# Latent self-attention, cross-attention and top-2 expert layer with layer norms

A Trainium2 kernel in raw Bass, and a series of changes to it. Each change is traced through the code, then its result is given.

The kernel runs raw per-engine programs in two blocks, with semaphores to order the engines. The first block loads the projection and cross-attention weights, fills buffers and folds the cross-attention weights. In the second, every engine loops over B = 4 batches: the q and k projections go through DRAM scratch into `qs`, `kas` and `kbs`, attention and cross-attention follow, and Pool scatters the rows `x2` and `x2b` into `xs` by the offsets in `slots`. After the batches, NB = 72 blocks of 128 sorted rows pass through the experts with buffers of depth DEEP = 4, and Pool scatters each result `yb` into `sums`. The two contributions for each row are then added, normalised and stored to `out`.

## The inputs

The reference program's inputs, by name, type and shape:

~~~text
x: float32 [4, 1024, 256]
ctx_1024: float32 [4, 77, 256]
mask_BxSxS2_bk1: bool [4, 1024, 77]
L0_attn_W_kv_down: float32 [256, 128]
L0_attn_W_k_up: float32 [128, 256]
L0_attn_W_v_up: float32 [128, 256]
L0_attn_W_q: float32 [256, 256]
L0_attn_W_q_rope: float32 [256, 32]
L0_attn_W_k_rope: float32 [128, 32]
L0_attn_W_o: float32 [256, 256]
L0_xattn_q_w: float32 [256, 256]
L0_xattn_q_b: float32 [256]
L0_xattn_k_w: float32 [256, 256]
L0_xattn_k_b: float32 [256]
L0_xattn_v_w: float32 [256, 256]
L0_xattn_v_b: float32 [256]
L0_ffn_Wr: float32 [8, 256]
L0_ffn_w1: float32 [8, 256, 512]
L0_ffn_w3: float32 [8, 256, 512]
L0_ffn_w2: float32 [8, 512, 256]
~~~

## The kernel

This version passes the check below. Parts that the changes do not touch are left out, as marked.

~~~python
from contextlib import ExitStack
import numpy as np
import concourse.bass as bass
from concourse import mybir
F32 = mybir.dt.float32
F32R = mybir.dt.float32r
BF16 = mybir.dt.bfloat16
U32 = mybir.dt.uint32
U8 = mybir.dt.uint8
ALU = mybir.AluOpType
ACT = mybir.ActivationFunctionType
AX = mybir.AxisListType
P = 128
B, T, D = 4, 1024, 256
NT = T // P
NH, HD, DR, DC = 16, 16, 32, 128
NS, NSP = 77, 96
E = 8
HG = 4
NG = NH // HG
F = 512
NB = 2 * B * T // P + E
CAP = B * T + P
ROWS = E * CAP + E * P
W_ROW = D + 2
KROWS = 2 * (HD + DR)
ATT_SCALE = 1.0 / float(np.sqrt(HD + DR))
X_SCALE = 1.0 / 16.0
EPS = 1e-5
MASKED = -1e9 / X_SCALE
CAUSAL = -1e30
HALF = T // 2
W_KV, W_Q, W_QR, W_KU, W_VU, W_KR, W_O = 0, 256, 768, 896, 1152, 1408, 1472
W_COLS = 1984
PROJ = ([("x", c, h) for h in range(2) for c in range(2)] + [("ckv", 0, h) for h in range(2)]
        + [("q", c, h) for c in range(2) for h in range(2)] + [("k", c, h) for c in range(2) for h in range(2)]
        + [("qr", 0, h) for h in range(2)] + [("kr", 0, h) for h in range(2)] + [("v", 0, j) for j in range(4)])
N_PROJ = len(PROJ)
N_SPLIT = 14
RING = 6
# ... lines 41 to 44 left out
N_PV = len(S2_STEPS)
class Steps:
    def __init__(self, eng, sem, base, per):
        self.eng, self.sem, self.base, self.per, self.n = eng, sem, base, per, 0
    def __call__(self, ins):
        ins.then_inc(self.sem, 1)
        self.n += 1
        self.eng.wait_ge(self.sem, self.base * self.per + self.n)
def layer(nc, x, ctxT, mask, w_all, kwT, qw, vwT, qb, kb, vb, wrT, w1, w3, w2, ident, causal_q, causal_k, before,
          numbers, filling, rope, out):
    ctx = ExitStack()
    with ctx:
        top = [16512]
        def at(name, shape, dt, offset=None):
            size = int(np.prod(shape[1:])) * mybir.dt.size(dt)
            if offset is None:
                offset = top[0]
                top[0] += (size + 63) // 64 * 64
            return nc.alloc_sbuf_tensor_at(name, shape, dt, offset=offset)
        def region(size):
            top[0] += size
            return top[0] - size
        def sem(name):
            return ctx.enter_context(nc.semaphore(name))
        idf = at("idf", [P, P], F32)
        cst_b = at("cst_b", [P, 3, P], BF16)
        idb, mask_q, mask_k = cst_b[:, 0, :], cst_b[:, 1, :], cst_b[:, 2, :]
        mark = at("mark", [P, 1], F32)
        nhalf = at("nhalf", [P, NT], F32)
        taken = at("taken", [P, E], F32)
        one = at("one", [P, P], F32)
        num = at("num", [P, NB], F32)
        kept = top[0]
        cs = at("cs", [2 * DR, T], F32)
        wh = at("wh", [P, W_COLS], F32R)
        wl = at("wl", [P, W_COLS], F32R)
        m_all = at("m_all", [P, 2, B, NSP], F32)
        brow = at("brow", [P, B, NSP], F32)
        vall = at("vall", [NSP, B, D], F32)
        wr = at("wr", [P, 2, NSP], F32)
        vaug = at("vaug", [P, NT, NH, HD + 1], F32)
        nmax = at("nmax", [P, HG * NT], F32)
        nmaxT = at("nmaxT", [HG * NT, P], F32R)
        xa = at("xa", [P, NT, D], F32)
        ckh = at("ckh", [P, T], F32R)
        ckl = at("ckl", [P, T], F32R)
# ... lines 91 to 151 left out
        ps = ctx.enter_context(nc.psum_tensor("ps", [P, 8, 512], F32))
        scr_q = nc.dram_tensor("scr_q", [B, 2, D, T], F32)
        scr_k = nc.dram_tensor("scr_k", [B, 2, D, T], F32)
        sums = nc.dram_tensor("sums", [2 * B * T + 2 * E * P, D], F32)
        xs = nc.dram_tensor("xs", [ROWS, W_ROW], F32)
# ... lines 157 to 161 left out
        with nc.Block() as block:
            @block.sync
            def _(sp):
                sp.dma_start(w_in[:, :], w_all).then_inc(s_w, 16)
                sp.dma_start(idf[:, :], ident).then_inc(s_c, 16)
                sp.dma_start(cst_f[:, 0, :], causal_q).then_inc(s_c, 16)
                sp.dma_start(cst_f[:, 1, :], causal_k).then_inc(s_c, 16)
                sp.dma_start(cs[:, :], rope).then_inc(s_c, 16)
                sp.dma_start(bef[:, :], before).then_inc(s_c, 16)
                sp.dma_start(num[:, :], numbers[:, 0:NB]).then_inc(s_c, 16)
                sp.dma_start(exp_at[:, :], numbers[:, NB:NB + E]).then_inc(s_c, 16)
                sp.dma_start(ids[:, :], numbers[:, NB + E:]).then_inc(s_c, 16)
                sp.wait_ge(s_init, 1)
                sp.dma_start(wr[:, :, 0:E], wrT.rearrange("(c p) e -> p c e", p=P)).then_inc(s_c, 16)
            @block.scalar
            def _(act):
                act.dma_start(cxT[:, :, :], ctxT.rearrange("(c p) n -> p c n", p=P)).then_inc(s_cx, 16)
                act.dma_start(kw_s[:, :, :], kwT.rearrange("(c p) n -> p c n", p=P)).then_inc(s_cx, 16)
                act.dma_start(qw_s[:, :, :], qw.rearrange("(c p) n -> p c n", p=P)).then_inc(s_cx, 16)
                act.dma_start(vw_s[:, :, :], vwT.rearrange("(c p) n -> p c n", p=P)).then_inc(s_cx, 16)
                act.dma_start(bias_s[:, 0:2], qb).then_inc(s_cx, 16)
                act.dma_start(bias_s[:, 2:4], kb).then_inc(s_cx, 16)
                act.dma_start(vb_b[:, :], vb.rearrange("(o n) -> o n", o=1).to_broadcast([P, D])).then_inc(s_cx, 16)
                act.wait_ge(s_w, 16)
                act.activation(wh[:, :], w_in[:, :], ACT.Copy).then_inc(s_wh, 1)
            @block.gpsimd
            def _(pool):
                pool.dma_start(xs[E * CAP:ROWS], filling[E * P:]).then_inc(s_sc, 16)
                pool.memset(wr[:, :, :], 0.0).then_inc(s_init, 1)
                pool.memset(m_all[:, :, :, :], 0.0).then_inc(s_init, 1)
                pool.memset(vall[:, :, :], 0.0).then_inc(s_init, 1)
                pool.memset(vaug[:, :, :, HD:HD + 1], 1.0).then_inc(s_init, 1)
                pool.memset(px[:, :, :], 0.0).then_inc(s_init, 1)
                pool.memset(one[:, :], 1.0).then_inc(s_init, 1)
                pool.memset(taken[:, :], 0.0).then_inc(s_init, 1)
                pool.memset(nhalf[:, :], -0.5).then_inc(s_init, 1)
                pool.wait_ge(s_init, 8)
                pool.memset(kas[KROWS:KROWS + 1, :, :, :].bitcast(F32), 1.0).then_inc(s_init, 1)
            @block.vector
            def _(dve):
                dve.memset(ps[:, 6:8, :], 0.0).then_inc(s_wl, 1)
                dve.wait_ge(s_c, 144)
                dve.tensor_copy(cst_b[:, 0, :], idf[:, :]).then_inc(s_wl, 1)
                dve.tensor_copy(cst_b[:, 1:3, :], cst_f[:, :, :]).then_inc(s_wl, 1)
                dve.wait_ge(s_cx, 112)
                for c in range(2):
                    dve.tensor_copy(qb_b[:, c, :], bias_s[:, c:c + 1].to_broadcast([P, P])).then_inc(s_qbb, 1)
                dve.wait_ge(s_wh, 1)
                dve.tensor_tensor(wl[:, :], w_in[:, :], wh[:, :].bitcast(F32), ALU.subtract).then_inc(s_wl, 1)
                dve.wait_ge(s_init, 9)
                for c in range(2):
                    dve.wait_ge(s_xk, c + 1)
                    dve.tensor_scalar(kxT[:, c, :], ps[:, c, 0:B * NS], bias_s[:, 2 + c:3 + c], None,
                                      ALU.add).then_inc(s_xk_read, 1)
                for b in range(B):
                    dve.wait_ge(s_xk, 3 + b)
                    dve.tensor_tensor(vall[0:NS, b, :], ps[0:NS, 2 + b, 0:D], vb_b[0:NS, :],
                                      ALU.add).then_inc(s_xm_read, 1)
                for c in range(2):
                    dve.wait_ge(s_xm, c + 1)
                    dve.tensor_copy(m_all[:, c, :, 0:NS],
                                    ps[:, c, 0:B * NS].rearrange("p (b n) -> p b n", b=B)).then_inc(s_xm_read, 1)
                dve.wait_ge(s_xm, 3)
                dve.tensor_copy(brow[:, :, 0:NS],
                                ps[:, 2, 0:B * NS].rearrange("p (b n) -> p b n", b=B)).then_inc(s_xm_read, 1)
            @block.tensor
            def _(pe):
                pe.wait_ge(s_cx, 112)
                for c in range(2):
                    for m in range(2):
                        ins = pe.matmul(ps[:, c, 0:B * NS], kw_s[:, m, c * P:(c + 1) * P], cxT[:, m, :],
                                        start=m == 0, stop=m == 1)
                    ins.then_inc(s_xk, 1)
                for b in range(B):
                    for m in range(2):
                        ins = pe.matmul(ps[0:NS, 2 + b, 0:D], cxT[:, m, b * NS:(b + 1) * NS], vw_s[:, m, :],
                                        start=m == 0, stop=m == 1)
                    ins.then_inc(s_xk, 1)
                pe.wait_ge(s_xk_read, 2)
                for c in range(2):
                    for q in range(2):
                        ins = pe.matmul(ps[:, c, 0:B * NS], qw_s[:, q, c * P:(c + 1) * P], kxT[:, q, :],
                                        start=q == 0, stop=q == 1)
                    ins.then_inc(s_xm, 1)
                pe.wait_ge(s_qbb, 2)
                pe.wait_ge(s_xm_read, 1)
                for q in range(2):
                    ins = pe.matmul(ps[:, 2, 0:B * NS], qb_b[:, q, :], kxT[:, q, :], start=q == 0, stop=q == 1)
                ins.then_inc(s_xm, 1)
# ... lines 251 to 257 left out
        s_mx = sem("max_rows_placed")
        s_s2, s_exp, s_pv = sem("scores_ready"), sem("probs_ready"), sem("probs_used")
        s_oT = sem("heads_out_copied")
        s_xr, s_mk = sem("residual_loaded"), sem("mask_loaded")
        s_t1, s_t1r = sem("attn_turned"), sem("attn_normed")
        s_t2, s_t2h, s_t2l = sem("attnT_ready"), sem("attnT_high"), sem("attnT_low")
        s_t3, s_t3r = sem("y_ready"), sem("y_added")
        s_ve1, s_pow1, s_ln1 = sem("var1_ready"), sem("rstd1_ready"), sem("x1_ready")
        s_t4, s_t4r = sem("x1T_ready"), sem("x1T_copied")
        s_t5, s_t5r, s_sh = sem("xscores_ready"), sem("xscores_read"), sem("xscores_shifted")
        s_xe = sem("xprobs_ready")
        s_t6, s_t6r = sem("xprobsT_ready"), sem("xprobsT_copied")
        s_t7, s_t7r = sem("xy_ready"), sem("xy_added")
        s_ve2, s_pow2, s_ln2 = sem("var2_ready"), sem("rstd2_ready"), sem("x2_ready")
        s_t8, s_t8r = sem("x2T_ready"), sem("x2T_copied")
        s_t9, s_t9r, s_le, s_lex = sem("logits_ready"), sem("logits_read"), sem("logits_shifted"), sem("logits_exp")
        s_stat, s_agg = sem("stats_ready"), sem("mean_var_ready")
        s_x2b, s_meta, s_oh, s_cnt = sem("second_rows_copied"), sem("gates_placed"), sem("onehots_ready"), sem("counts_ready")
        s_left = sem("rows_left")
        s_cr, s_slot = sem("counts_read"), sem("slots_ready")
        s_dve = sem("dve_step")
        DVE_STEPS = 4 * 2 + 1 + NT + 5 + 9 + 4 + 1 + 1 + 4 + 1
        def s1_at(g, n):
            return g * N_S1 + n
        def ring(i):
            return ps[:, i % RING, :]
        DEEP = 4
        assert r1 - kept >= 4 * 2 * E * 2 * F and kas_at == r1 + 32768 and qs_at == r1 + 65536
        w13h = at("w13h", [P, E, 2, 2, F], F32R, kept)
        w13l = at("w13l", [P, E, 2, 2, F], F32R, r1)
        w2s = at("w2s", [P, E, F // P, D], F32, qs_at)
        top[0] = kbs_at
        xb = at("xb", [P, DEEP, W_ROW], F32)
        cmp_ = at("cmp_", [P, 2, NB, E], F32, top[0])
        own = at("own", [P, 5, NB], F32, top[0] + 2 * NB * E * 4)
        sil = at("sil", [P, 2, F], F32)
        hid = at("hid", [P, 2, F], F32)
# ... lines 295 to 307 left out
        NQ, QT = 8, B * NT // 8
# ... lines 309 to 331 left out
        s_out = sem("out_saved")
        def over(n, k):
            return n > k if isinstance(n, int) else True
        def last(n):
            return isinstance(n, int) and n == NB - 1
        def over_blocks(eng, steps):
            for n in range(3):
                steps(n, n, 0)
            with eng.Fori(0, (NB - DEEP) // DEEP) as m:
                for k in range(3, 3 + DEEP):
                    steps(DEEP * m + k, k % DEEP, m + k // DEEP)
            steps(NB - 1, DEEP - 1, NB // DEEP - 1)
        def row0(eng, n):
            return eng.value_load(first[0:1, n:n + 1] if isinstance(n, int) else first[0:1, bass.ds(n, 1)],
                                  min_val=0, max_val=ROWS - P)
        with nc.Block() as block:
            @block.gpsimd
            def _(pool):
                pool.dma_start(xa[:, :, :], x[0].rearrange("(t p) d -> p t d", p=P)).then_inc(s_x, 16)
                with pool.Fori(0, B) as b:
                    pool.wait_ge(s_sc, b * 2 * NT * 16 + 16)
                    pool.tensor_tensor(mark[:, :], nhalf[:, 0:1], nhalf[:, 0:1], ALU.mult).then_inc(s_left, 1)
                    pool.wait_ge(s_ve1, b + 1)
                    pool.tensor_tensor(rstd[:, 0, :], ve[:, 0, :], nhalf[:, :], ALU.pow).then_inc(s_pow1, 1)
                    pool.wait_ge(s_pr, b * N_PROJ + 4)
                    pool.dma_start(xa[:, :, :], x[bass.ds((b + 1) % B, 1)].rearrange("o (t p) d -> p (o t) d", p=P)).then_inc(s_x, 16)
                    pool.wait_ge(s_ve2, b + 1)
                    pool.tensor_tensor(rstd[:, 1, :], ve[:, 1, :], nhalf[:, :], ALU.pow).then_inc(s_pow2, 1)
                    pool.wait_ge(s_meta, b * 2 + 2)
                    pool.wait_ge(s_x2b, b + 1)
                    pool.wait_ge(s_slot, b * 2 + 2)
                    pool.wait_ge(s_init, 9)
                    for t in range(NT):
                        for k, rows in enumerate((x2, x2b)):
                            pool.indirect_dma_start(
                                out=xs[:, :], out_offset=bass.IndirectOffsetOnAxis(slots[:, k, t:t + 1], 0),
                                in_=rows[:, t, :], in_offset=None).then_inc(s_sc, 16)
                def send(n, d, uses):
                    pool.wait_ge(s_yc, n + 1)
                    pool.wait_ge(s_own, 1)
                    pool.indirect_dma_start(out=sums[:, :], out_offset=bass.IndirectOffsetOnAxis(ib[:, d, :], 0),
                                            in_=yb[:, d, :], in_offset=None).then_inc(s_ys[d], 16)
                over_blocks(pool, send)
                for q in range(NQ):
                    pool.wait_ge(s_zv, q + 1)
                    pool.tensor_tensor(zrs[:, q, :], zve[:, q, :], nhalf[:, 0:QT], ALU.pow).then_inc(s_zp, 1)
            @block.sync
            def _(sp):
                def load_heads(b, g, h):
                    p, cols = g % 2, slice(h * HALF, (h + 1) * HALF)
                    for scr, dst, parts in ((scr_q, qs, (0, 1)), (scr_k, kas, (0, 0))):
                        for r, part in enumerate(parts):
                            src = scr[bass.ds(b, 1), part, g * HG * HD:(g + 1) * HG * HD, cols]
                            sp.dma_start(dst[r * HD:(r + 1) * HD, p, :, cols].bitcast(F32),
                                         src.rearrange("o (h r) n -> r (o h) n", r=HD)).then_inc(s_qk[p][h], 16)
                def load_klow(b, g, h):
                    cols = slice(h * HALF, (h + 1) * HALF)
                    for r in range(2):
                        src = scr_k[bass.ds(b, 1), 1, g * HG * HD:(g + 1) * HG * HD, cols]
                        sp.dma_start(kbs[r * HD:(r + 1) * HD, :, cols].bitcast(F32),
                                     src.rearrange("o (h r) n -> r (o h) n", r=HD)).then_inc(s_kb[h], 16)
                def place_rope(dst, part, sem_):
                    for h in range(2):
                        cols = slice(h * HALF, (h + 1) * HALF)
                        for k in range(2):
                            src = rs[:, part + (k if part == 0 else 0), cols].bitcast(F32)
                            sp.dma_start(dst[DR + k * DR:2 * DR + k * DR, :, cols].bitcast(F32),
                                         src.rearrange("p (o n) -> p o n", o=1).to_broadcast([DR, HG, HALF])
                                         ).then_inc(sem_[h], 16)
                with sp.Fori(0, B) as b:
                    for m in range(8):
                        name, c, h = PROJ[6 + m]
                        sp.wait_ge(s_pl, b * N_SPLIT + 7 + m)
                        dst = (scr_q if name == "q" else scr_k)[bass.ds(b, 1), :, c * P:(c + 1) * P, h * HALF:(h + 1) * HALF]
                        sp.dma_start(dst.rearrange("o s p n -> p (o s) n"), stg[:, m % 4, :, :].bitcast(F32)
                                     ).then_inc(s_stg[m % 4], 16)
                    for s in s_stg:
                        sp.wait_ge(s, b * 32 + 32)
                    sp.wait_ge(s_left, b + 1)
                    for h in range(2):
                        load_heads(b, 0, h)
                    sp.wait_ge(s_rs, b * 4 + 4)
                    place_rope(qs[:, 0], 0, s_qk[0])
                    place_rope(kas[:, 0], 2, s_qk[0])
                    for h in range(2):
                        load_klow(b, 0, h)
                    place_rope(kbs, 3, s_kb)
                    for h in range(2):
                        load_heads(b, 1, h)
                    place_rope(qs[:, 1], 0, s_qk[1])
                    place_rope(kas[:, 1], 2, s_qk[1])
                    for g in range(NG):
                        sp.wait_ge(s_s1r, b * NG * N_S1 + s1_at(g + 1, 0))
                        sp.dma_start(qs[KROWS:KROWS + 1, g % 2, :, :].bitcast(F32),
                                     nmaxT[:, :].bitcast(F32)).then_inc(s_mx, 16)
                        if g >= 1:
                            for h in range(2):
                                sp.wait_ge(s_s2, (b * NG + g - 1) * N_S2 + (8 * HG if h == 0 else N_S2))
                                load_klow(b, g, h)
                                if g + 1 < NG:
                                    load_heads(b, g + 1, h)
                    sp.wait_ge(s_s2, (b + 1) * NG * N_S2)
                    sp.dma_start(xr[:, :, :], x[bass.ds(b, 1)].rearrange("o (t p) d -> p (o t) d", p=P)).then_inc(s_xr, 16)
                    sp.dma_start(mk[:, :, :], mask[bass.ds(b, 1)].rearrange("o (t p) n -> p (o t) n", p=P)).then_inc(s_mk, 16)
                for e in range(E):
                    if e == 0:
                        sp.wait_ge(s_pv, B * NG * N_PV)
                    for k, w in enumerate((w1, w3)):
                        sp.dma_start(w13l[:, e, k, :, :].bitcast(F32), w[e].rearrange("(c p) f -> p c f", p=P)
                                     ).then_inc(s_wst[2 * e + k], 16)
                sp.wait_ge(s_took, 1)
                for e in range(E):
                    n_e = sp.value_load(cnti[0:1, 2, e:e + 1].bitcast(U32), min_val=0, max_val=B * T)
                    sp.dma_start(xs[bass.ds(n_e + e * CAP, P)], filling[e * P:(e + 1) * P]).then_inc(s_pad, 16)
                sp.wait_ge(s_own, 1)
                sp.wait_ge(s_pad, 16 * E)
                sp.wait_ge(s_sc, B * 2 * NT * 16 + 16)
                def fetch(n, d):
                    if over(n, 3):
                        sp.wait_ge(s_xt, n - 3)
                        sp.wait_ge(s_mt, n - 3)
                        sp.wait_ge(s_xhf, n - 3)
                    sp.wait_ge(s_own, 1)
                    sp.dma_start(xb[:, d, :], xs[bass.ds(row0(sp, n), P)]).then_inc(s_xb[d], 16)
                for n in range(DEEP):
                    fetch(n, n)
                for e in range(E):
                    sp.dma_start(w2s[:, e, :, :], w2[e].rearrange("(c p) d -> p c d", p=P)).then_inc(s_w2, 16)
                with sp.Fori(1, NB // DEEP) as m:
                    for d in range(DEEP):
                        fetch(DEEP * m + d, d)
                for d in range(DEEP):
                    sp.wait_ge(s_ys[d], NB // DEEP * 16)
                sp.wait_ge(s_y, NB)
                for q in range(NQ):
                    sp.dma_start(z[:, q, :, :], sums[q * QT * P:(q + 1) * QT * P].rearrange("(t p) d -> p t d", p=P)
                                 ).then_inc(s_z[q], 16)
                for q in range(NQ):
                    sp.wait_ge(s_zn, (q + 1) * QT)
                    t0 = q * QT
                    sp.dma_start(out[t0 // NT, t0 % NT * P:(t0 % NT + QT) * P].rearrange("(t p) d -> p t d", p=P),
                                 z[:, q, :, :]).then_inc(s_out, 16)
                sp.wait_ge(s_out, NQ * 16)
            @block.tensor
            def _(pe):
                def products(outp, terms, last=True, first=True):
                    for n, (a, w) in enumerate(terms):
                        ins = pe.matmul(outp, a, w, start=first and n == 0, stop=last and n == len(terms) - 1)
                    return ins
                def parts(ah, al, bh, bl):
                    return [(ah, bh), (al, bh), (ah, bl)]
                def wsl(o, n):
                    return wh[:, o:o + n], wl[:, o:o + n]
                def s1_unit(b, g, n):
                    slot = (s1_at(g, n) % 2) * 2
                    if s1_at(g, n) >= 2:
                        pe.wait_ge(s_s1r, b * NG * N_S1 + s1_at(g, n) - 1)
                    if n < N_S1 - 1:
                        i, h = S1_UNITS[n]
                        for bank in range((i * P) // HALF + 1):
                            k0, k1 = bank * HALF, min((bank + 1) * HALF, (i + 1) * P)
# ... lines 493 to 499 left out
                    else:
                        pe.wait_ge(s_s1r, b * NG * N_S1 + s1_at(g, n))
                        pe.transpose(ps[0:HG * NT, slot, 0:P], nmax[:, :], idf[:, :]).then_inc(s_s1, 1)
                def s2_unit(b, g, u, h):
# ... lines 504 to 507 left out
                    if n >= 2:
                        pe.wait_ge(s_exp, b * NG * N_S2 + n - 1)
                    diag = q0 == j * P
                    pe.matmul(o, kas[:, g % 2, h, j * P:(j + 1) * P], qs[:, g % 2, h, q0:q1], start=True, stop=False)
# ... lines 512 to 516 left out
                def pv_step(b, g, u):
                    j, c = S2_STEPS[u]
                    q0, q1 = max(j * P, c * HALF), (c + 1) * HALF
                    if u == 0 and g > 0:
                        pe.wait_ge(s_oT, b * NG + g)
                    pe.wait_ge(s_exp, (b * NG + g) * N_S2 + (u + 1) * HG)
                    last = S2_STEPS.index((3, 0)) if c == 0 else N_PV - 1
                    for h in range(HG):
                        ins = pe.matmul(ps[h * 32:h * 32 + HD + 1, 6 + c, q0 - c * HALF:HALF],
                                        vaug[:, j, g * HG + h, :], pT[:, u % 3, h, 0:q1 - q0],
                                        start=j == 0, stop=u == last, tile_position=(0, h * 32))
                    ins.then_inc(s_pv, 1)
                with pe.Fori(0, B) as b:
                    freed = {"v": (s_vc, 4), "qr": (s_rr, 4), "kr": (s_rr, 4)}
# ... lines 531 to 571 left out
                    def heads_here(g, h):
                        p, k = g % 2, g // 2
                        pe.wait_ge(s_qk[p][h], b * 192 + (128 if k == 0 else 192))
                    def klow_here(g, h):
                        pe.wait_ge(s_kb[h], b * 160 + 64 + 32 * g)
# ... lines 577 to 581 left out
                    for g in range(NG):
                        pe.wait_ge(s_mx, (b * NG + g + 1) * 16)
                        klow_here(g, 0)
                        done = 0
# ... lines 586 to 601 left out
                        assert g + 1 == NG or done == N_S1
                    pe.wait_ge(s_oT, b * NG + NG)
                    for t in range(NT + 1):
                        if t < NT:
# ... lines 606 to 626 left out
                    def turn(src, ready, done_sem, copied):
                        for t in range(NT):
                            pe.wait_ge(ready, b * NT + t + 1)
                            if t >= 2:
                                pe.wait_ge(copied, b * NT + t - 1)
                            for c in range(2):
                                ins = pe.transpose(ps[:, t % 2, c * P:(c + 1) * P], src[:, t, c * P:(c + 1) * P], idf[:, :])
                            ins.then_inc(done_sem, 1)
# ... lines 635 to 667 left out
                    pe.wait_ge(s_cr, b * 2 + 2)
                pe.wait_ge(s_own, 1)
                def turn_rows(n, d, uses):
                    p = d % 2
                    pe.wait_ge(s_xb[d], (uses + 1) * 16)
                    for c in range(2):
                        ins = pe.transpose(ps[:, p, c * P:(c + 1) * P], xb[:, d, c * P:(c + 1) * P], idf[:, :])
                    ins.then_inc(s_xt, 1)
                def expert(n):
                    return pe.value_load(owner[0:1, n:n + 1] if isinstance(n, int) else owner[0:1, bass.ds(n, 1)],
                                         min_val=0, max_val=E - 1)
                def wide(w, e, *at_):
                    return w[(slice(None), bass.ds(e, 1)) + at_ + (slice(None),)].rearrange("p o f -> p (o f)")
                def y_block(n, p, e):
                    pe.wait_ge(s_hc, n + 1)
                    if over(n, 0):
                        pe.wait_ge(s_yc, n)
                    else:
                        pe.wait_ge(s_w2, E * 16)
                    for c in range(F // P):
                        ins = pe.matmul(ps[:, 7, 0:D], hidT[:, p, c, :], wide(w2s, e, c), start=c == 0, stop=c == F // P - 1)
                    ins.then_inc(s_y, 1)
                def block_steps(n, d, uses):
                    p = d % 2
                    e = expert(n)
# ... lines 693 to 713 left out
            def _(act):
                with act.Fori(0, B) as b:
                    def high(unit, dst):
                        act.wait_ge(s_pr, b * N_PROJ + unit + 1)
                        act.activation(dst, ring(unit), ACT.Copy).then_inc(s_ph, 1)
# ... lines 719 to 733 left out
                    for g in range(NG):
                        for u, (j, c) in enumerate(S2_STEPS):
                            n_q = (c + 1) * HALF - max(j * P, c * HALF)
                            if g * N_PV + u >= 3:
                                act.wait_ge(s_pv, b * NG * N_PV + g * N_PV + u - 2)
                            for h in range(HG):
                                n = g * N_S2 + u * HG + h
                                act.wait_ge(s_s2, b * NG * N_S2 + n + 1)
                                act.activation(pT[:, u % 3, h, 0:n_q], ps[:, 4 + n % 2, 0:n_q], ACT.Exp,
                                               scale=ATT_SCALE).then_inc(s_exp, 1)
                        act.wait_ge(s_pv, (b * NG + g + 1) * N_PV)
                        act.activation(oT[:, g, :], ps[:, 6:8, :].rearrange("p c n -> p (c n)"), ACT.Copy).then_inc(s_oT, 1)
                    for t in range(NT):
# ... lines 747 to 751 left out
                    def copies(ready, dst, done_sem):
                        for t in range(NT):
                            act.wait_ge(ready, b * NT + t + 1)
                            act.activation(dst[:, :, t, :], ps[:, t % 2, 0:D].rearrange("p (c n) -> p c n", c=2),
                                           ACT.Copy).then_inc(done_sem, 1)
# ... lines 757 to 769 left out
                for n in range(2 * E):
                    act.wait_ge(s_wst[n], 16)
                    act.activation(w13h[:, n // 2, n % 2, :, :], w13l[:, n // 2, n % 2, :, :].bitcast(F32),
                                   ACT.Copy).then_inc(s_wsh, 1)
                def high(n, p):
                    act.wait_ge(s_xt, n + 1)
                    if over(n, 1):
                        act.wait_ge(s_h3, n - 1)
                    act.activation(xbh[:, p, :, :], ps[:, p, 0:D].rearrange("p (c n) -> p c n", c=2), ACT.Copy).then_inc(s_xh, 1)
                def block_steps(n, d, uses):
                    p = d % 2
                    if not last(n):
# ... lines 782 to 786 left out
                    if over(n, 1):
                        act.wait_ge(s_yc, n - 1)
                    act.activation(xhf[:, p, :], xb[:, d, 0:D], ACT.Copy, scale=0.5).then_inc(s_xhf, 1)
                    act.wait_ge(s_ht, n + 1)
                    if over(n, 1):
                        act.wait_ge(s_y, n - 1)
                    act.activation(hidT[:, p, :, :], ps[:, 6, :].rearrange("p (c n) -> p c n", c=F // P), ACT.Copy).then_inc(s_hc, 1)
                high(0, 0)
                over_blocks(act, block_steps)
                for d in range(DEEP):
                    act.wait_ge(s_ys[d], NB // DEEP * 16)
                act.wait_ge(s_y, NB)
                for q in range(NQ):
                    act.dma_start(z2[:, q, :, :], sums[B * T + q * QT * P:B * T + (q + 1) * QT * P].rearrange(
                        "(t p) d -> p t d", p=P)).then_inc(s_z2[q], 16)
                for q in range(NQ):
                    act.wait_ge(s_zb, q + 1)
                    for t in range(QT):
                        act.activation(z[:, q, t, :], z[:, q, t, :], ACT.Identity, bias=zbi[:, q, t:t + 1],
                                       scale=zrs[:, q, t:t + 1]).then_inc(s_zn, 1)
            @block.vector
            def _(dve):
                with dve.Fori(0, B) as b:
                    step = Steps(dve, s_dve, b, DVE_STEPS)
                    def low(s, unit, dst, high_):
                        dve.wait_ge(s_ph, b * N_SPLIT + s + 1)
                        dve.tensor_tensor(dst, ring(unit), high_.bitcast(F32), ALU.subtract).then_inc(s_pl, 1)
# ... lines 814 to 834 left out
                    for g in range(NG):
                        for n in range(N_S1):
                            slot = (s1_at(g, n) % 2) * 2
                            dve.wait_ge(s_s1, b * NG * N_S1 + s1_at(g, n) + 1)
                            if n < N_S1 - 1:
                                i, h = S1_UNITS[n]
# ... lines 841 to 844 left out
                            else:
                                if g > 0:
                                    dve.wait_ge(s_mx, (b * NG + g) * 16)
                                dve.tensor_copy(nmaxT[:, :], ps[0:HG * NT, slot, 0:P]).then_inc(s_s1r, 1)
                    dve.wait_ge(s_xr, b * 16 + 16)
# ... lines 850 to 852 left out
                    def stats(k, t, src):
                        if t > 0:
                            dve.wait_ge(s_stat, b * 2 * NT + k * NT + t)
                        dve.bn_stats(st[:, k, t, :], src).then_inc(s_stat, 1)
                        if t > 0:
                            dve.bn_aggr(mv[:, k, t - 1, :], st[:, k, t - 1, :]).then_inc(s_agg, 1)
                    for t in range(NT + 1):
                        if t < NT:
# ... lines 861 to 863 left out
                            dve.tensor_tensor(att[:, t, :].rearrange("p (h d) -> p h d", h=NH), po[:, :, 0:HD],
                                              rden[:, t % 2, :].rearrange("p (h o) -> p h o", o=1).to_broadcast([P, NH, HD]),
                                              ALU.mult).then_inc(s_t1r, 1)
                        if t >= 1:
                            u = t - 1
# ... lines 869 to 875 left out
                    def norm(k, buf, s_ve, s_pow, s_ln):
                        def add_eps(t0, t1, n):
                            dve.wait_ge(s_agg, b * 2 * NT + k * NT + n)
                            return dve.tensor_scalar(ve[:, k, t0:t1], mv[:, k, t0:t1, 1], EPS, None, ALU.add)
                        dve.wait_ge(s_stat, b * 2 * NT + (k + 1) * NT)
                        add_eps(0, NT - 1, NT - 1)
                        dve.bn_aggr(mv[:, k, NT - 1, :], st[:, k, NT - 1, :]).then_inc(s_agg, 1)
                        add_eps(NT - 1, NT, NT).then_inc(s_ve, 1)
                        dve.wait_ge(s_pow, b + 1)
                        for t in range(NT):
                            dve.tensor_scalar(buf[:, t, 0:D], buf[:, t, 0:D], mv[:, k, t, 0:1], rstd[:, k, t:t + 1],
                                              ALU.subtract, ALU.mult).then_inc(s_ln, 1)
                    norm(0, x1, s_ve1, s_pow1, s_ln1)
                    for hf in range(2):
# ... lines 890 to 905 left out
                    for t in range(NT):
                        dve.wait_ge(s_t7, b * NT + t + 1)
                        dve.scalar_tensor_tensor(x2[:, t, 0:D], ps[:, 6 + t % 2, 0:D], sx[:, 2, t:t + 1], x1[:, t, :],
                                                 ALU.mult, ALU.add).then_inc(s_t7r, 1)
                        dve.wait_ge(s_t7r, b * NT + t + 1)
                        stats(1, t, x2[:, t, 0:D])
# ... lines 912 to 926 left out
                    def spread(buf, j):
                        return sl[:, j, :].rearrange("p (t o) -> p t o", o=1)[:, buf, :]
                    def probs(hf):
                        return dve.tensor_tensor(lg[:, 2, hf, :], lg[:, 1, hf, :], spread(hf, 2).to_broadcast([P, NT // 2, E]), ALU.mult)
                    def find(call, hf):
                        for t in range(hf.start, hf.stop):
                            ins = call(t)
                        return ins
                    def best(t):
                        return dve.max(top8[:, t, :], lg[:, 2, t, :])
                    def where(t):
                        return dve.max_index(idx8[:, t, :], top8[:, t, :], lg[:, 2, t, :])
                    def both(hf):
                        return dve.tensor_tensor(sl[:, 3, hf], top8[:, hf, 0], top8[:, hf, 1], ALU.add)
# ... lines 941 to 953 left out
                    for k, rows in enumerate((x2, x2b)):
                        dve.tensor_tensor(rows[:, :, D:D + 1], top8[:, :, k:k + 1], g_of, ALU.mult)
                        dve.tensor_scalar(rows[:, :, D + 1], ids[:, :], float(k * B * T), None, ALU.add).then_inc(s_meta, 1)
                    step(dve.tensor_copy(picks[:, :, :], idx8[:, :, 0:2]))
                    for k in range(2):
# ... lines 959 to 981 left out
                def step(ins):
                    n_step[0] += 1
                    ins.then_inc(s_rstep, 1)
                    dve.wait_ge(s_rstep, n_step[0])
                dve.tensor_copy(cnti[:, 2, :], taken[:, :]).then_inc(s_took, 1)
                step(dve.tensor_scalar(cnti[:, 0, :], taken[:, :], float(P - 1), None, ALU.add))
                step(dve.tensor_scalar(cnti[:, 1, :], cnti[:, 0, :], 7, None, ALU.logical_shift_right))
# ... lines 989 to 998 left out
                step(dve.tensor_tensor(first[:, :], own[:, 3, :], own[:, 4, :], ALU.add))
                dve.tensor_scalar(owner[:, :], own[:, 0, :], float(E - 1), None, ALU.min).then_inc(s_own, 1)
                for n in range(2 * E):
                    e, k = n // 2, n % 2
# ... lines 1003 to 1005 left out
                def low(n, p):
                    dve.wait_ge(s_xh, n + 1)
                    dve.tensor_tensor(xbl[:, p, :, :], ps[:, p, 0:D].rearrange("p (c n) -> p c n", c=2),
                                      xbh[:, p, :, :].bitcast(F32), ALU.subtract).then_inc(s_xl, 1)
                def gate(n, d, uses):
                    p = d % 2
                    dve.wait_ge(s_si, n + 1)
                    dve.wait_ge(s_h3, n + 1)
                    if over(n, 1):
                        dve.wait_ge(s_ht, n - 1)
                    dve.tensor_tensor(hid[:, p, :], ps[:, 4 + p, :], sil[:, p, :], ALU.mult).then_inc(s_hd, 1)
                    if over(n, 3):
                        dve.wait_ge(s_ys[d], uses * 16)
                    dve.tensor_copy(gb[:, d, :], xb[:, d, D:D + 1])
                    dve.tensor_copy(ib[:, d, :], xb[:, d, D + 1:D + 2]).then_inc(s_mt, 1)
                def y_out(n, d):
                    dve.wait_ge(s_y, n + 1)
                    dve.wait_ge(s_mt, n + 1)
                    dve.wait_ge(s_xhf, n + 1)
                    dve.scalar_tensor_tensor(yb[:, d, :], ps[:, 7, 0:D], gb[:, d, :], xhf[:, d % 2, :],
                                             ALU.mult, ALU.add).then_inc(s_yc, 1)
                def block_steps(n, d, uses):
                    if not last(n):
                        low(n + 1, (d + 1) % 2)
                    gate(n, d, uses)
                    if over(n, 0):
                        y_out(n - 1, (d - 1) % DEEP)
# ... lines 1033 to 1035 left out
                def shift(q):
                    dve.wait_ge(s_zp, q + 1)
                    dve.scalar_tensor_tensor(zbi[:, q, :], zmv[:, q, :, 0], -1.0, zrs[:, q, :],
                                             ALU.mult, ALU.mult).then_inc(s_zb, 1)
                for q in range(NQ):
                    dve.wait_ge(s_z[q], 16)
                    dve.wait_ge(s_z2[q], 16)
                    dve.tensor_tensor(z[:, q, :, :], z[:, q, :, :], z2[:, q, :, :], ALU.add).then_inc(s_za, 1)
# ... lines 1044 to 1054 left out
def rope_tables():
    inv = (np.float32(1.0) / np.power(np.float32(10000.0), np.arange(0, DR, 2, dtype=np.float32) / np.float32(DR))).astype(np.float32)
    ang = np.outer(np.arange(T, dtype=np.float32), inv).astype(np.float32)
    c, s = np.cos(ang).astype(np.float32).T, np.sin(ang).astype(np.float32).T
    return np.ascontiguousarray(np.concatenate([c, c, -s, s], 0))
def chunks(w):
    return np.concatenate([w[i:i + P] for i in range(0, w.shape[0], P)], 1)
def kernel(**inputs):
# ... lines 1063 to 1067 left out
    numbers = np.tile(np.concatenate([np.arange(NB), np.arange(E) * CAP, np.zeros(NT)]).astype(np.float32), (P, 1))
# ... lines 1069 to 1086 left out
    args = {k: nc.dram_tensor(k, v.shape, mybir.dt.from_np(v.dtype), kind="ExternalInput").ap() for k, v in arrays.items()}
    args["out"] = nc.dram_tensor("out", (B, T, D), F32, kind="ExternalOutput").ap()
# ... lines 1089 to 1092 left out
~~~

## The check

Each version is built for the chip and then run in the instruction-level simulator with its race detector on. The run must end, and the outputs must be finite and agree with the reference within bounds. A version can fail by a data race (a PSUM bank conflict among them), a semaphore race, a deadlock, NaN or inf, wrong values, a read of memory that it has not written, or a refusal by the build. The simulator fills memory that was never written with NaN and refuses most reads of bytes that still belong to an earlier tile.

## Change 1, to the kernel above

This one passes the check and is taken as given; a later change starts from it.

~~~diff
--- before.py
+++ after.py
@@ -69,7 +69,7 @@
         idf = at("idf", [P, P], F32)
         cst_b = at("cst_b", [P, 3, P], BF16)
         idb, mask_q, mask_k = cst_b[:, 0, :], cst_b[:, 1, :], cst_b[:, 2, :]
-        mark = at("mark", [P, 1], F32)
+        mark = at("mark", [P, 2], F32)
         nhalf = at("nhalf", [P, NT], F32)
         taken = at("taken", [P, E], F32)
         one = at("one", [P, P], F32)
@@ -273,7 +273,7 @@
         s_t9, s_t9r, s_le, s_lex = sem("logits_ready"), sem("logits_read"), sem("logits_shifted"), sem("logits_exp")
         s_stat, s_agg = sem("stats_ready"), sem("mean_var_ready")
         s_x2b, s_meta, s_oh, s_cnt = sem("second_rows_copied"), sem("gates_placed"), sem("onehots_ready"), sem("counts_ready")
-        s_left = sem("rows_left")
+        s_left, s_held = sem("rows_left"), sem("wait_before_scatter_met")
         s_cr, s_slot = sem("counts_read"), sem("slots_ready")
         s_dve = sem("dve_step")
         DVE_STEPS = 4 * 2 + 1 + NT + 5 + 9 + 4 + 1 + 1 + 4 + 1
@@ -350,7 +350,7 @@
                 pool.dma_start(xa[:, :, :], x[0].rearrange("(t p) d -> p t d", p=P)).then_inc(s_x, 16)
                 with pool.Fori(0, B) as b:
                     pool.wait_ge(s_sc, b * 2 * NT * 16 + 16)
-                    pool.tensor_tensor(mark[:, :], nhalf[:, 0:1], nhalf[:, 0:1], ALU.mult).then_inc(s_left, 1)
+                    pool.tensor_tensor(mark[:, 0:1], nhalf[:, 0:1], nhalf[:, 0:1], ALU.mult).then_inc(s_left, 1)
                     pool.wait_ge(s_ve1, b + 1)
                     pool.tensor_tensor(rstd[:, 0, :], ve[:, 0, :], nhalf[:, :], ALU.pow).then_inc(s_pow1, 1)
                     pool.wait_ge(s_pr, b * N_PROJ + 4)
@@ -360,15 +360,16 @@
                     pool.wait_ge(s_meta, b * 2 + 2)
                     pool.wait_ge(s_x2b, b + 1)
                     pool.wait_ge(s_slot, b * 2 + 2)
-                    pool.wait_ge(s_init, 9)
+                    pool.tensor_tensor(mark[:, 1:2], nhalf[:, 0:1], nhalf[:, 0:1], ALU.mult).then_inc(s_held, 1)
                     for t in range(NT):
                         for k, rows in enumerate((x2, x2b)):
                             pool.indirect_dma_start(
                                 out=xs[:, :], out_offset=bass.IndirectOffsetOnAxis(slots[:, k, t:t + 1], 0),
                                 in_=rows[:, t, :], in_offset=None).then_inc(s_sc, 16)
                 def send(n, d, uses):
+                    pool.wait_ge(s_held, B + n)
                     pool.wait_ge(s_yc, n + 1)
-                    pool.wait_ge(s_own, 1)
+                    pool.tensor_tensor(mark[:, 1:2], nhalf[:, 0:1], nhalf[:, 0:1], ALU.mult).then_inc(s_held, 1)
                     pool.indirect_dma_start(out=sums[:, :], out_offset=bass.IndirectOffsetOnAxis(ib[:, d, :], 0),
                                             in_=yb[:, d, :], in_offset=None).then_inc(s_ys[d], 16)
                 over_blocks(pool, send)
@@ -407,7 +408,6 @@
                                      ).then_inc(s_stg[m % 4], 16)
                     for s in s_stg:
                         sp.wait_ge(s, b * 32 + 32)
-                    sp.wait_ge(s_left, b + 1)
                     for h in range(2):
                         load_heads(b, 0, h)
                     sp.wait_ge(s_rs, b * 4 + 4)
@@ -416,6 +416,7 @@
                     for h in range(2):
                         load_klow(b, 0, h)
                     place_rope(kbs, 3, s_kb)
+                    sp.wait_ge(s_left, b + 1)
                     for h in range(2):
                         load_heads(b, 1, h)
                     place_rope(qs[:, 1], 0, s_qk[1])
~~~

## Change 2, to the kernel above

~~~diff
--- before.py
+++ after.py
@@ -360,7 +360,7 @@
                     pool.wait_ge(s_meta, b * 2 + 2)
                     pool.wait_ge(s_x2b, b + 1)
                     pool.wait_ge(s_slot, b * 2 + 2)
-                    pool.wait_ge(s_init, 9)
+                    pool.wait_ge(s_init, 10)
                     for t in range(NT):
                         for k, rows in enumerate((x2, x2b)):
                             pool.indirect_dma_start(
~~~

The change raises the count that the Pool program awaits on `s_init`, just before the scatters into `xs`, from 9 to 10. Two things are to be checked: whether the increments of `s_init` in the whole kernel bring it to 10 by that point, and whether `slots`, `x2` and `x2b` are complete when the scatters that follow the wait read them.

The first block raises `s_init` on Pool: eight memsets from `wr` to `nhalf`, then `pool.wait_ge(s_init, 8)`, then the memset of row KROWS of `kas`. That makes 9, and `dve.wait_ge(s_init, 9)` treats nine as the whole set. In the second block Pool's steps add to `s_left`, `s_pow1`, `s_pow2`, `s_sc`, `s_ys` and `s_zp`, and its DMAs of `xa` to `s_x`. In trip b = 0 the count is 9 against 10, and Pool parks.

The waits on `s_meta`, `s_x2b` and `s_slot` still stand above and guard the scatter operands, but no scatter is issued.

Pool does not reach trip b = 1, where the write of `mark` would bring `s_left` to 2. Sync in its trip b = 1 stops at `sp.wait_ge(s_left, b + 1)`. Its head loads and its DMA of `nmaxT` come after that, so `s_mx` stays at NG * 16 = 64. Tensor's `pe.wait_ge(s_mx, (b * NG + g + 1) * 16)` needs 80, so batch 1 cannot finish. The program deadlocks.

Verdict: it deadlocks.

Result: the version deadlocked.

~~~text
DeadlockException: Deadlock detected!
simulate(): machine quiescent with 15 timeline(s) still parked — deadlock:
  The program has branches, so an instruction said to be still to come may never run.
  Core 0: PL is stuck at I-302 (RegisterMove, just before kernel.py:366): init_done (Sem106) is 9 and must be >= 10. Everything found on this core that adds to it has run; PL I-161 (Memset, kernel.py:199) is the last in program order.
  Core 0: DVE is stuck at I-6043 (TensorReduce, kernel.py:842): scores_for_max (Sem129) is 132 and must be >= 133. PE I-1214 (Matmult, kernel.py:497) adds 1 on each pass of its loop, and PE is stuck in that loop at I-1213; 131 more instructions would add to it.
  Core 0: SP is stuck at I-492 (DMACopy, kernel.py:385): rows_left (Sem173) is 1 and must be >= 2. PL I-276 (TensorTensor, kern
~~~

## Change 3, on top of change 1

~~~diff
--- before.py
+++ after.py
@@ -367,9 +367,8 @@
                                 out=xs[:, :], out_offset=bass.IndirectOffsetOnAxis(slots[:, k, t:t + 1], 0),
                                 in_=rows[:, t, :], in_offset=None).then_inc(s_sc, 16)
                 def send(n, d, uses):
-                    pool.wait_ge(s_held, B + n)
                     pool.wait_ge(s_yc, n + 1)
-                    pool.tensor_tensor(mark[:, 1:2], nhalf[:, 0:1], nhalf[:, 0:1], ALU.mult).then_inc(s_held, 1)
+                    pool.wait_ge(s_own, 1)
                     pool.indirect_dma_start(out=sums[:, :], out_offset=bass.IndirectOffsetOnAxis(ib[:, d, :], 0),
                                             in_=yb[:, d, :], in_offset=None).then_inc(s_ys[d], 16)
                 over_blocks(pool, send)
~~~

The change takes the `s_held` wait and the write of `mark[:, 1:2]` out of `send`, and puts a wait on `s_own` between the `s_yc` wait and the indirect DMA. Two things are to be checked: whether the scatter into `sums` starts only after `ib` and `yb` for its block are complete, and whether no remaining wait needs the increments of `s_held` that `send` made.

Vector's `gate` copies column D + 1 of `xb` into `ib[:, d, :]` and raises `s_mt`. `y_out` waits with `dve.wait_ge(s_mt, n + 1)`, writes `yb[:, d, :]` and raises `s_yc` on completion. So `pool.wait_ge(s_yc, n + 1)` in `send` covers both operands of block n. The added `s_own` wait needs 1, which Vector's write of `owner` gives before the block loop. Reuse is guarded as well: from n = 4 on, `gate` waits for `s_ys[d]` to reach `uses * 16` before it rewrites `ib`.

In the version it starts from, `s_held` is raised in the loop over `b` and in `send`, and awaited only in `send`. That wait and that increment leave together, so four increments remain and nothing awaits them.

The four remaining writes of `mark[:, 1:2]` stay ordered. In the next trip Pool runs the `rstd[:, 0, :]` step after the earlier write; Vector awaits its `s_pow1` inside `norm` and later raises `s_meta`, which Pool awaits before writing again. The Trainium skill's TensorE page states that each Q7 core is strict FIFO, so the later completion includes the earlier one.

Verdict: it passes the check.

Result: the version passed the check.

## Change 4, to the kernel above

~~~diff
--- before.py
+++ after.py
@@ -360,7 +360,6 @@
                     pool.wait_ge(s_meta, b * 2 + 2)
                     pool.wait_ge(s_x2b, b + 1)
                     pool.wait_ge(s_slot, b * 2 + 2)
-                    pool.wait_ge(s_init, 9)
                     for t in range(NT):
                         for k, rows in enumerate((x2, x2b)):
                             pool.indirect_dma_start(
~~~

The change deletes the Pool program's wait for `s_init` to reach 9, so that the wait on `s_slot` comes directly before the scatters into `xs`. Two things are to be checked: whether the `s_slot` wait alone keeps the first indirect DMA from reading `slots` before they are complete, and whether the memsets counted by `s_init` are ordered before their readers without the deleted wait.

Above the scatters stand `pool.wait_ge(s_meta, b * 2 + 2)`, `pool.wait_ge(s_x2b, b + 1)` and `pool.wait_ge(s_slot, b * 2 + 2)`, all unchanged. The last asks for 2, 4, 6 and 8 over the four trips. `s_init` counts nine memsets, of `wr`, `m_all`, `vall`, `vaug`, `px`, `one`, `taken`, `nhalf` and a row of `kas`; none writes `slots`. Pool meets that wait in its own program before it issues the indirect DMAs. No offset is therefore read before `s_slot` is reached, and the deleted wait added nothing to that order.

Pool's reads of `nhalf` follow `pool.wait_ge(s_init, 8)` in its first-block program, which covers the eighth memset; the first such read, for `mark`, stands above the deleted line. Vector passes `dve.wait_ge(s_init, 9)` in the first block, ahead of all its second-block work. Its `s_xk_read` increments come after that wait, and Tensor awaits two of them. Sync has `sp.wait_ge(s_init, 1)` before it loads over `wr`. Each of these orders stands without the deleted line.

Verdict: it passes the check.

Result: the version passed the check.
